# A change to a kernel

A Trainium2 kernel in raw Bass. Each change is traced through the code before it is run; then its result is given, and at the end why.

## The inputs

The reference program's inputs, by name, type and shape:

~~~text
L0_attn_hidden_states: float32 [8, 512, 128]
L0_attn_norm_w: float32 [128]
L0_attn_in_proj_w: float32 [128, 5152]
L0_attn_conv_w: float32 [3072, 4]
L0_attn_conv_b: float32 [3072]
L0_attn_dt_bias: float32 [32]
L0_attn_A_log: float32 [32]
L0_attn_D: float32 [32]
L0_attn_gate_norm_w: float32 [2048]
L0_attn_out_proj_w: float32 [2048, 128]
L0_ffn_ln1_g: float32 [128]
L0_ffn_ln1_b: float32 [128]
L0_ffn_w1: float32 [512, 128]
L0_ffn_b1: float32 [512]
L0_ffn_ln2_g: float32 [512]
L0_ffn_ln2_b: float32 [512]
L0_ffn_w2: float32 [128, 512]
L0_ffn_b2: float32 [128]
~~~

## The kernel

This version passes the check below. Parts that the changes do not touch are left out, as marked.

~~~python
from contextlib import ExitStack
import numpy as np
import concourse.bass as bass
from concourse import mybir
F32 = mybir.dt.float32
F32R = mybir.dt.float32r
BF16 = mybir.dt.bfloat16
ALU = mybir.AluOpType
ACT = mybir.ActivationFunctionType
AX_X = mybir.AxisListType.X
P = 128
NB, S, DM = 8, 512, 128
H, HP, G, NS, KW = 32, 64, 8, 64, 4
DI = H * HP
CH = S // P
NCH = NB * CH
UNITS, R = G // 2, 4
SLOTS = UNITS * R
TILES = 10
CONVS = 6
HID = 512
HT = HID // P
EPS = 1e-5
MAGIC = 1.5 * 2.0 ** 23
Z0, X0, B0, C0, DT0 = 0, DI, 2 * DI, 2 * DI + G * NS, 2 * DI + 2 * G * NS
DPROJ = DT0 + H
PLAN = [[2], [3, 4], [0, 1], [5]]
CONV_ORDER = [(q, t) for q in range(UNITS) for r in range(R) for t in PLAN[r]]
NCONV = len(CONV_ORDER)
def tap_numbers():
    found, n = {}, 0
    for q in range(UNITS):
        for r in range(R):
            for shift in range(1, KW):
                for t in PLAN[r]:
                    found[q, t, shift] = n
                    n += 1
    return found
TAP = tap_numbers()
NTAP = len(TAP)
LAG_SSD, LAG_M, LAG_STATE, LAG_Y, LAG_SUM, LAG_VAR, LAG_FACTOR, LAG_NORM, LAG_OUT = 4, 5, 6, 7, 8, 12, 13, 14, 15
SUM_SLOTS, QUANT_SLOTS, QUANT_END = (5, 6), (6, 7), 12
EARLY_STEPS = {12: -2, 13: -1, 14: 0}
XN_SLOT = 7
XO_SLOT = LAG_OUT
def back(b, n, lag):
    m = n - lag
    while m < 0:
        b, m = b - 1, m + SLOTS
    if isinstance(b, int) and not 0 <= b < NB:
        return None
    return b, m
def following(b):
    return None if isinstance(b, int) and b + 1 >= NB else b + 1
def misc_plan():
    plan = []
    for q in range(UNITS):
        for r in range(R):
            n = 4 * q + r
            plan.append((n, "xt", LAG_SSD, 0))
            plan.append((n, "s", LAG_STATE, 0))
            if r == 0:
                plan.append((n, "var", LAG_VAR, 0))
                plan += [(n, "cb", LAG_SSD, 0), (n, "cb", LAG_SSD, 1)]
            if r == 1:
                plan.append((n, "bt", LAG_M, 0))
                plan.append((n, "rbc", LAG_FACTOR, 0))
            if n == XO_SLOT:
                plan.append((n, "xo", SLOTS, 0))
            if n == XN_SLOT:
                plan.append((n, "xn", 0, 0))
    return plan
MISC = misc_plan()
PR_ORDER = [(0, 0), (0, 1), (1, 0), (0, 2), (1, 1), (0, 3), (1, 2), (1, 3)]
PIECE = NB * S // 4
ROOT_STEPS = (2, 10)
DT_STEPS = 16
def pr_rest_of(part, piece):
    return PR_ORDER.index((part, piece)) + 1
PROJ = [(4 * q + r, t) for q in range(UNITS) for r in range(R) for t in PLAN[r] + ["z"]]
assert len(PROJ) % 2 == 0
FIRST_BANKS = (0, 4, 1, 5, 6, 7)
def proj_position(n, t):
    return PROJ.index((n, t))
assert len(MISC) % 2 == 0
def log1p_series(degree=9):
    fit = np.polynomial.chebyshev.Chebyshev.interpolate(lambda x: np.log1p(0.5 + 0.5 * x) / (0.5 + 0.5 * x), degree)
    return [float(c) * 2.0 ** k for k, c in enumerate(np.polynomial.chebyshev.cheb2poly(fit.coef))]
def build(nc, hid_in, norm_w, in_w, conv_w, conv_b, dt_bias, a_log, d_skip, gnorm_w, out_w,
          ln1_g, ln1_b, w1, b1, ln2_g, ln2_b, w2, b2, out):
    ctx = ExitStack()
    with ctx:
        def sb(name, shape, dt=F32):
            return ctx.enter_context(nc.sbuf_tensor(name, shape, dt))
        def pb(name, shape, dt=F32):
            return ctx.enter_context(nc.psum_tensor(name, shape, dt))
        def sem(name):
            return ctx.enter_context(nc.semaphore(name))
# ... lines 99 to 124 left out
        dt_all = sb("dt_all", [P, NCH, H])
        da_parts = sb("da_parts", [96, NB * S], BF16)
        pr_parts = sb("pr_parts", [96, NB * S], BF16)
        xn_dram = nc.dram_tensor("xn_scratch", (P, NCH, DM), F32, kind="Internal").ap()
        res_dram = nc.dram_tensor("residual_scratch", (P, NCH, DM), F32, kind="Internal").ap()
        x1_dram = nc.dram_tensor("x1_scratch", (P, NCH, DM), F32, kind="Internal").ap()
# ... lines 131 to 140 left out
        xdt = sb("xdt", [P, 4, S])
# ... lines 142 to 154 left out
        def xn_of(ring, b):
            return ring[:, bass.ds(b % 2, 1), :].rearrange("p a s -> p (a s)")
        def chan_of(q, t):
            return 0 if t == 0 else 1 + (CONVS - 1) * (q % 2) + t - 1
        bank = [pb(f"bank{i}", [P, S]) for i in range(8)]
        proj_bank, bc_bank, misc_bank, y_bank, out_bank = bank[0:2], bank[2:4], bank[4:6], bank[6], bank[7]
        def tile_bank(b, n, t):
            if isinstance(b, int) and b == 0 and n < R:
                return bank[FIRST_BANKS[CONV_ORDER.index((0, t))]]
            return proj_bank[proj_position(n, t) % 2]
# ... lines 165 to 217 left out
        da_copied = sem("da_copied")
        pr_t = sem("pr_t")
        pr_split = sem("pr_split")
        wo_scaled = sem("wo_scaled")
        proj_ready = sem("proj_ready")
        z_ready = sem("z_ready")
        xnt_ready = sem("xnt_ready")
        staged = sem("staged")
        res_stored = sem("res_stored")
        xn_stored = sem("xn_stored")
        res_loaded = sem("res_loaded")
        x1_stored = sem("x1_stored")
        hi_done = sem("hi_done")
        lo_done = sem("lo_done")
        acc_init = sem("acc_init")
        tap = sem("tap")
        silu_done = sem("silu_done")
        gate_done = sem("gate_done")
        cb_ready = sem("cb_ready")
        cb_copied = sem("cb_copied")
        bt_ready = sem("bt_ready")
        bt_copied = sem("bt_copied")
        xt_ready = sem("xt_ready")
        xdt_done = sem("xdt_done")
        xw_done = sem("xw_done")
        bc_ready = sem("bc_ready")
        scanned = sem("scanned")
        cdec_done = sem("cdec_done")
        pend_done = sem("pend_done")
        m_done = sem("m_done")
        s_ready = sem("s_ready")
        hstep = sem("hstep")
        hbd_done = sem("hbd_done")
        y_ready = sem("y_ready")
        skipped = sem("skipped")
        gated_done = sem("gated_done")
        sq_done = sem("sq_done")
        ssum_step = sem("ssum_step")
        var_ready = sem("var_ready")
        var_copied = sem("var_copied")
        rstd_done = sem("rstd_done")
        rexp_done = sem("rexp_done")
        rbc_ready = sem("rbc_ready")
        rbc_copied = sem("rbc_copied")
        normed = sem("normed")
        out_copied = sem("out_copied")
        xo_ready = sem("xo_ready")
        x1_done = sem("x1_done")
        pr_scan = sem("pr_scan")
# ... lines 267 to 279 left out
        f_gelu = sem("f_gelu")
        f_hstats = sem("f_hstats")
        f_haggr = sem("f_haggr")
        f_heps = sem("f_heps")
        f_hr = sem("f_hr")
        f_nrm = sem("f_nrm")
        f_nt = sem("f_nt")
        f_ntcopy = sem("f_ntcopy")
        f_mm2 = sem("f_mm2")
        f_out = sem("f_out")
        f_stored = sem("f_stored")
        b1_load = sem("b1_load")
        b_load = sem("b_load")
        q_load = sem("q_load")
        q_ones = sem("q_ones")
        q_abs = sem("q_abs")
        q_tot = sem("q_tot")
        q_step = sem("q_step")
        q_t = sem("q_t")
        q_copied = sem("q_copied")
        def after(eng, s, per, b, i):
            if isinstance(b, int) and b * per + i + 1 <= 0:
                return
            eng.wait_ge(s, b * per + (i + 1))
        def raw_t(i):
            return work[:, 1024 * i:1024 * i + 1024].rearrange("p (c d) -> p c d", d=DM)
        qw, qt = conv[:, 0:2, :], conv[:, 2:4, :]
        ones = xn_stage[:, 0, :]
        qs = xn_stage[:, 1, :]
        fx = cbs[:, :, :].rearrange("p a (c d) -> p a c d", d=DM)
        fres = gflat.rearrange("p (c d) -> p c d", d=DM)
        fxn = xdt[:, 0, :].rearrange("p (c d) -> p c d", d=DM)
        fxt = xdt[:, 1, :]
        bias1 = xdt[:, 2, :]
        bias2 = xdt[:, 3, 0:DM]
        fh = gate[:, :, :]
        fge = lm[:, :, :, :].rearrange("p (k a) b s -> p k (a b) s", k=2)
        fnt = cdec[:, :, :]
        fst = xn_stage[:, 2:4, :].rearrange("p c d -> p (c d)")
        bn_x = fst[:, 0:6 * CH].rearrange("p (c k) -> p c k", k=6)
        mv_x = fst[:, 32:32 + 2 * CH].rearrange("p (c k) -> p c k", k=2)
        ve_x, r_x = fst[:, 48:48 + CH], fst[:, 64:64 + CH]
        bn_h = fst[:, 128:128 + 6 * CH].rearrange("p (c k) -> p c k", k=6)
        mv_h = fst[:, 160:160 + 2 * CH].rearrange("p (c k) -> p c k", k=2)
        ve_h, r_h = fst[:, 176:176 + CH], fst[:, 192:192 + CH]
        h_bank, nt_bank = (bank[1], bank[2], bank[6], bank[3]), (bank[4], bank[7])
        def ffn_steps(step, loop):
            step(1, 1, 0)
            with loop(1, NB // 2 - 1) as k:
                step(k * 2, 0, k)
                step(k * 2 + 1, 1, k)
            for i in range(NB - 2, NB + 2):
                step(i, i % 2, i // 2)
        def early(step, b, n):
            if b == NB and n in EARLY_STEPS:
                i = EARLY_STEPS[n]
                step(i, i % 2, i // 2)
        def there(i, shift):
            return not isinstance(i, int) or 0 <= i + shift < NB
        def reach(eng, s, value, per, more=0):
            if isinstance(value, int) and value * per + more <= 0:
                return
            eng.wait_ge(s, value * per + more)
        def tile_sources(q):
            found = []
            bsrc = raw_w2[:, P * q:P * q + P]
            csrc = raw_w2[:, G * NS + P * q:G * NS + P * q + P]
            found.append((0, (bsrc, lambda w: w[:, q, 0, :])))
            found.append((1, (csrc, lambda w: w[:, q, 1, :])))
            for t0, at in ((2, X0), (CONVS, Z0)):
                src = raw_w[:, at + 512 * q:at + 512 * q + 512].rearrange("p (a r d) -> p r a d", a=2, r=R)
                found.append((t0, (src, lambda w, t0=t0: w[:, q, t0:t0 + R, :].rearrange("p r (a d) -> p r a d", a=2))))
            return found
        NSMALL = 2 + 2 * UNITS * 4 + 4 + 4
        def misc_position(kind, n, k=0):
            return [j for j, x in enumerate(MISC) if x[0] == n and x[1] == kind][k]
        def misc_of(kind, n, k=0):
            return misc_bank[misc_position(kind, n, k) % 2][:, :]
        block = ctx.enter_context(nc.Block())
        @block.sync
        def _(sp):
# ... lines 361 to 367 left out
            with nc.allow_non_contiguous_dma(reason="small parameters"):
                sp.dma_start(dtb[:, :], dt_bias.rearrange("(o h) -> o h", o=1).broadcast_to([P, H])).then_inc(small_loaded, 16)
                sp.dma_start(alog[:, :], a_log.rearrange("(o h) -> o h", o=1).broadcast_to([P, H])).then_inc(small_loaded, 16)
                for a in range(2):
                    half = slice(HP * a, HP * a + HP)
                    for q in range(UNITS):
# ... lines 374 to 379 left out
                        sp.dma_start(dskip[half, R * q:R * q + R],
                                     d_skip.rearrange("(q a r) -> q a r", q=UNITS, a=2)[q, a:a + 1].broadcast_to([HP, R])).then_inc(small_loaded, 16)
                for t, at in ((0, DI), (1, DI + G * NS)):
                    sp.dma_start(cw[:, :, t, :], conv_w[at:at + G * NS].rearrange("(q p) k -> p q k", p=P)).then_inc(small_loaded, 16)
                    sp.dma_start(cb_bias[:, :, t], conv_b[at:at + G * NS].rearrange("(q p) -> p q", p=P)).then_inc(small_loaded, 16)
                sp.dma_start(fg1[:, :], ln1_g.rearrange("(p o) -> p o", o=1)).then_inc(small_loaded, 16)
                sp.dma_start(fb1[:, :], ln1_b.rearrange("(p o) -> p o", o=1)).then_inc(small_loaded, 16)
                sp.dma_start(fg2[:, :], ln2_g.rearrange("(t p) -> p t", p=P)).then_inc(small_loaded, 16)
                sp.dma_start(fb2[:, :], ln2_b.rearrange("(t p) -> p t", p=P)).then_inc(small_loaded, 16)
            for a in range(2):
                src = out_w.rearrange("(q a r p) d -> a p q r d", q=UNITS, a=2, r=R)[a]
                for q in range(UNITS):
                    sp.dma_start(w_out[HP * a:HP * a + HP, R * q:R * q + R, :], src[:, q]).then_inc(wo_loaded, 16)
            for i in range(4):
                sp.wait_ge(xn_done, i + 1)
# ... lines 395 to 400 left out
            def batch(b):
                if following(b) is not None:
                    sp.wait_ge(xnt_ready, b + 1)
                    sp.dma_start(xn_stage[:, :, :], xn_dram[:, bass.ds((b + 1) * CH, CH), :]).then_inc(staged, 16)
                if not (isinstance(b, int) and b == 0):
                    sp.wait_ge(x1_done, b)
                    sp.dma_start(x1_dram[:, bass.ds((b - 1) * CH, CH), :], r_stage[:, :, :]).then_inc(x1_stored, 16)
                    sp.wait_ge(x1_stored, b * 16)
                if not (isinstance(b, int) and b == NB):
                    sp.dma_start(r_stage[:, :, :], res_dram[:, bass.ds(b * CH, CH), :]).then_inc(res_loaded, 16)
            batch(0)
            with sp.Fori(1, NB - 1) as b:
# ... lines 413 to 417 left out
            def load(i, par):
                reach(sp, f_xn, i, CH, CH)
                sp.dma_start(fx[:, par, :, :], x1_dram[:, bass.ds((i + 2) * CH, CH), :]).then_inc(f_loaded[par], 16)
            def step(i, par, k):
                if there(i, 2) and not (isinstance(i, int) and i <= 1):
                    load(i, par)
            sp.wait_ge(m_done, NB * SLOTS)
            sp.wait_ge(y_ready, NB * SLOTS)
            for i in range(-2, 0):
                load(i, i % 2)
# ... lines 428 to 437 left out
        def _(gp):
# ... lines 439 to 461 left out
            for a in range(2):
                gp.wait_ge(consts, 12 + 3 * UNITS + a)
                gp.memset(blockones[HP * a:HP * a + HP, a:a + 1], 1.0).then_inc(consts, 1)
            gp.wait_ge(consts, 26)
            for i in range(4):
                gp.wait_ge(t_done, i + 1)
                gp.tensor_tensor(xg[i], xg[i], xc[i], ALU.add).then_inc(resid, 1)
            n_hi = 0
            for q in range(UNITS):
                for t0, src in tile_sources(q):
                    n_hi += 1
                    gp.wait_ge(whi, n_hi)
                    gp.tensor_tensor(src[1](w_lo), src[0], src[1](w_hi).bitcast(F32), ALU.subtract).then_inc(wlo, 1)
            gp.wait_ge(da_part, 3)
            gp.wait_ge(da_rest, 2)
            gp.memset(da_split[0:1, :], 0.0).then_inc(da_split_done, 1)
            gp.wait_ge(pr_rest, len(PR_ORDER))
            def slot(b, n):
                q, r = divmod(n, R)
                if back(b, n, LAG_NORM) is not None:
                    bb, m = back(b, n, LAG_NORM)
                    v = m // R
                    after(gp, rbc_copied, UNITS, bb, v)
                    after(gp, sq_done, SLOTS, bb, m)
                    gp.tensor_tensor(gated[:, v % 2, m % R, :], gated[:, v % 2, m % R, :], rbs[:, :], ALU.mult).then_inc(normed, 1)
                ssd = back(b, n, LAG_M)
                if ssd is not None:
                    bb, m = ssd
                    mq, mr = divmod(m, R)
                    after(gp, xdt_done, SLOTS, bb, m)
                    after(gp, scanned, 2 * SLOTS, bb, 2 * m + 1)
                    after(gp, s_ready, SLOTS, bb, m - 2)
                    for a in range(2):
                        ldec = (lm[:, mr, a, :].rearrange("p (c i) -> p c i", c=CH)[:, 0:CH - 1, P - 1:P]
                                .broadcast_to([P, CH - 1, HP]))
                        gp.tensor_tensor(xw[:, mr % 2, :, HP * a:HP * a + HP],
                                         xdt[:, mr, :].rearrange("p (c d) -> p c d", c=CH)[:, 0:CH - 1, HP * a:HP * a + HP],
                                         ldec, ALU.mult).then_inc(xw_done, 1)
                    after(gp, cb_copied, 2 * UNITS, bb, 2 * mq + 1)
                    after(gp, xw_done, 2 * SLOTS, bb, 2 * m + 1)
                    gp.tensor_tensor(lm[:, mr, :, :], lm[:, mr, :, :], cbs[:, :, :], ALU.mult).then_inc(m_done, 1)
                yy = back(b, n, LAG_SUM)
                if yy is not None and yy[1] % R > 0:
                    bb, m = yy
                    after(gp, sq_done, SLOTS, bb, m)
                    after(gp, ssum_step, 3 * UNITS, bb, 3 * (m // R) + m % R - 2)
                    gp.tensor_tensor(ssum[:, m // R % 2, :], ssum[:, m // R % 2, :], sq[:, :], ALU.add).then_inc(ssum_step, 1)
                if r == 0 and back(b, n, LAG_VAR) is not None:
                    bb, m = back(b, n, LAG_VAR)
                    v = m // R
                    after(gp, var_copied, UNITS, bb, v)
                    after(gp, rexp_done, UNITS, bb, v - 1)
                    gp.tensor_tensor(rtok[:, :], vtok[:, :], neghalf[:, 0:2 * CH], ALU.pow).then_inc(rstd_done, 1)
            def step(i, par, k):
# ... lines 516 to 527 left out
                if there(i, -1):
                    if isinstance(i, int) and i == 1:
                        gp.wait_ge(b_load, 32)
                    rest = fres[:, bass.ds((i - 1) * CH, CH), :]
                    gp.tensor_tensor(rest, rest, bias2[:, :].unsqueeze(1).broadcast_to([P, CH, DM]), ALU.add).then_inc(f_xb, 1)
            for n in range(SLOTS):
# ... lines 534 to 544 left out
        def _(act):
# ... lines 546 to 551 left out
            for b in range(NB):
                if b == 1:
                    act.wait_ge(w2_loaded, 32)
                    act.activation(raw_w2, raw_w2, ACT.Copy, scale=nw[:, :]).then_inc(w_norm, 1)
                act.wait_ge(xn_t, b + 1)
                if b >= 2:
                    act.wait_ge(dt_mm, b - 1)
                act.activation(xn_cm[b % 2][:, :], bank[b % 2][:, :], ACT.Copy).then_inc(xn_copied, 1)
            act.wait_ge(xnt_ready, 1)
            act.activation(xn_hi[:, 0, :], bank[6][:, :], ACT.Copy).then_inc(hi_done, 1)
            act.wait_ge(dt_raw, 2)
            act.activation(wk[1], wk[0], ACT.Abs).then_inc(raw_parts, 1)
            act.wait_ge(raw_parts, 1)
            act.activation(wk[1], wk[1], ACT.Exp, scale=-1.0).then_inc(dtstep_a, 1)
            act.wait_ge(dt_aux, 2)
            act.activation(aexp[:, :, :], aexp[:, :, :], ACT.Exp).then_inc(dtstep_a, 1)
            act.wait_ge(w_loaded, 16)
            act.activation(raw_w, raw_w, ACT.Copy, scale=nw[:, :]).then_inc(w_norm, 1)
            act.wait_ge(w_norm, 2)
            for q in range(UNITS):
                for t0, src in tile_sources(q):
                    act.activation(src[1](w_hi), src[0], ACT.Copy).then_inc(whi, 1)
            act.wait_ge(wo_loaded, 16 * 2 * UNITS)
            act.wait_ge(small_loaded, NSMALL * 16)
            for k in range(SLOTS):
                act.activation(w_out[:, k, :], w_out[:, k, :], ACT.Copy, scale=gnw[:, k:k + 1]).then_inc(wo_scaled, 1)
            act.wait_ge(dtstep_v, DT_STEPS)
            act.activation(wk[4], wk[4], ACT.Exp, scale=-1.0).then_inc(dtstep_a, 1)
            act.wait_ge(dtstep_a, 3)
            act.wait_ge(xn_stored, 64)
            parts = da_split.rearrange("p (c k h) -> p c k h", k=3, h=H)
            def da_copy(k):
                act.wait_ge(da_rest, k)
                act.activation(parts[:, :, k, :], (wk[4], wk[2], wk[3])[k].rearrange("p (c h) -> p c h", h=H), ACT.Copy).then_inc(da_part, 1)
            def pr_copies(high, mid):
                if high is not None:
                    act.wait_ge(pr_scan, (high + 1) * 2 * CH)
                    act.activation(pr_parts[0:H, PIECE * high:PIECE * (high + 1)], prod[:, PIECE * high:PIECE * (high + 1)], ACT.Copy).then_inc(pr_high, 1)
                if mid is not None:
                    act.wait_ge(pr_rest, pr_rest_of(0, mid))
                    tok = slice(PIECE * mid, PIECE * (mid + 1))
                    act.activation(pr_parts[H:2 * H, tok], prod_rest[:, tok], ACT.Copy).then_inc(pr_mid, 1)
                    act.wait_ge(pr_mid, mid + 1)
                    act.activation(prod[:, tok], pr_parts[H:2 * H, tok], ACT.Copy).then_inc(pr_back, 1)
            def da_rows(i):
                act.wait_ge(da_t, i + 1)
                act.activation(da_parts[:, S * i:S * i + S], bank[6 + i % 2][0:96, 0:S // 2].bitcast(BF16), ACT.Copy).then_inc(da_copied, 1)
            da_copy(0)
            pr_copies(0, None)
# ... lines 601 to 606 left out
            def slot(b, n):
                q, r = divmod(n, R)
                real = not (isinstance(b, int) and b == NB)
                st = back(b, n, LAG_STATE + 1)
                if st is not None:
                    bb, m = st
                    after(act, hstep, 3 * SLOTS, bb, 3 * m + 2)
                    after(act, y_ready, SLOTS, bb, m - 2)
                    for a in range(2):
                        half = slice(HP * a, HP * a + HP)
                        act.activation(hbd[half, m % 2, :, half], hpk[half, m % 2, :, :], ACT.Copy).then_inc(hbd_done, 1)
                if real:
                    for t in PLAN[r]:
                        ci = CONV_ORDER.index((q, t))
                        after(act, proj_ready, NCONV, b, ci)
                        after(act, silu_done, NCONV, b, ci - 4)
                        act.activation(conv[:, ci % 4, :], tile_bank(b, n, t)[:, :], ACT.Identity,
                                       scale=cw[:, q, t, KW - 1:KW], bias=cb_bias[:, q, t:t + 1]).then_inc(acc_init, 1)
                prev = back(b, n, 1)
                if prev is not None:
                    bb, m = prev
                    pq, prr = divmod(m, R)
                    for t in PLAN[prr]:
                        i = CONV_ORDER.index((pq, t))
                        after(act, tap, NTAP, bb, TAP[pq, t, KW - 1])
                        if t == 0:
                            after(act, bt_ready, UNITS, bb, pq - 1)
                            after(act, cb_ready, 2 * UNITS, bb, 2 * (pq - 1) + 1)
                        elif t == 1:
                            after(act, cdec_done, SLOTS, bb, 4 * (pq - 2) + 3)
                        else:
                            after(act, skipped, SLOTS, bb, 4 * (pq - 2) + t - 2)
                        act.activation(chan[:, chan_of(pq, t), :], conv[:, i % 4, :], ACT.Silu).then_inc(silu_done, 1)
                yy = back(b, n, LAG_SUM)
                if yy is not None:
                    bb, m = yy
                    after(act, gated_done, SLOTS, bb, m)
                    v = m // R
                    if m % R == 0:
                        after(act, var_ready, UNITS, bb, v - 2)
                        after(act, ssum_step, 3 * UNITS, bb, 3 * v - 1)
                        dst = ssum[:, v % 2, :]
                    else:
                        after(act, ssum_step, 3 * UNITS, bb, 3 * v + m % R - 2)
                        dst = sq[:, :]
                    act.activation(dst, gated[:, v % 2, m % R, :], ACT.Square).then_inc(sq_done, 1)
                if r == 1 and back(b, n, LAG_FACTOR) is not None:
                    bb, m = back(b, n, LAG_FACTOR)
                    v = m // R
                    after(act, rstd_done, UNITS, bb, v)
                    after(act, rbc_ready, UNITS, bb, v - 1)
                    act.activation(rexp[:, :, :], rtok[:, :].unsqueeze(2).broadcast_to([P, 2 * CH, HP]), ACT.Copy).then_inc(rexp_done, 1)
                ssd = back(b, n, LAG_SSD)
                if n == XN_SLOT and following(b) is not None:
                    after(act, xnt_ready, 1, b, 1)
                    act.activation(xn_of(xn_hi, following(b)), misc_of("xn", n), ACT.Copy).then_inc(hi_done, 1)
                if n == XO_SLOT - 1 and back(b, n, SLOTS) is not None:
                    bb, _ = back(b, n, SLOTS)
                    after(act, out_step, SLOTS, bb, SLOTS - 1)
                    after(act, xo_ready, 1, bb, -1)
                    act.activation(ocm[:, :], out_bank[:, :], ACT.Copy).then_inc(out_copied, 1)
                if r == 0 and back(b, n, LAG_VAR) is not None:
                    bb, m = back(b, n, LAG_VAR)
                    v = m // R
                    after(act, var_ready, UNITS, bb, v)
                    after(act, rstd_done, UNITS, bb, v - 1)
                    act.activation(vtok[:, :], misc_of("var", n)[:, 0:2 * CH], ACT.Identity, scale=1.0 / (DI // G),
                                   bias=eps_c[:, 0:1]).then_inc(var_copied, 1)
                if r == 1 and back(b, n, LAG_M) is not None:
                    bb, m = back(b, n, LAG_M)
                    v = m // R
                    after(act, bt_ready, UNITS, bb, v)
                    after(act, s_ready, SLOTS, bb, m - 1)
                    act.activation(bt[:, :, :], misc_of("bt", n).rearrange("p (c d) -> p c d", c=CH), ACT.Copy).then_inc(bt_copied, 1)
                if ssd is not None:
                    bb, m = ssd
                    after(act, z_ready, SLOTS, bb, m)
                    after(act, gated_done, SLOTS, bb, m - 4)
                    act.activation(gate[:, m % R, :], proj_bank[proj_position(n, "z") % 2][:, :], ACT.Silu).then_inc(gate_done, 1)
                if r == 0 and ssd is not None:
                    bb, m = ssd
                    v = m // R
                    for a in range(2):
                        after(act, cb_ready, 2 * UNITS, bb, 2 * v + a)
                        after(act, m_done, SLOTS, bb, m - 1)
                        act.activation(cbs[:, a, :], misc_of("cb", n, a), ACT.Copy).then_inc(cb_copied, 1)
                if r == 1 and back(b, n, LAG_FACTOR) is not None:
                    bb, m = back(b, n, LAG_FACTOR)
                    v = m // R
                    after(act, rbc_ready, UNITS, bb, v)
                    after(act, normed, SLOTS, bb, 4 * v - 1)
                    act.activation(rbs[:, :], misc_of("rbc", n), ACT.Copy).then_inc(rbc_copied, 1)
            def step(i, par, k):
                if there(i, 0):
# ... lines 701 to 710 left out
                if there(i, 2):
                    reach(act, f_t, i, 1, 3)
                    reach(act, f_mm1, i, CH, 2 * CH)
                    act.activation(fxt, bank[0][:, :], ACT.Identity, scale=fg1[:, :], bias=fb1[:, :]).then_inc(f_tcopy, 1)
                if there(i, -2):
                    reach(act, f_out, i, 1, -1)
                    act.dma_start(out_v[bass.ds(i - 2, 1)].rearrange("b p c d -> p (b c) d"),
                                  fres[:, bass.ds((i - 2) * CH, CH), :]).then_inc(f_stored, 16)
            slot(0, 0)
            for i in range(NB):
                da_rows(i)
                if i == 0:
                    pr_copies(None, 3)
            act.wait_ge(pr_rest, len(PR_ORDER))
            for n in range(1, SLOTS):
                slot(0, n)
# ... lines 727 to 729 left out
            for b in (NB - 1, NB):
                for n in range(SLOTS):
# ... lines 732 to 736 left out
                    if (b, n) == (NB, QUANT_END):
                        for k in range(2):
                            act.wait_ge(q_t, k + 1)
                            act.activation((w1t, w2t)[k][:, :], bank[2 + k][:, :], ACT.Copy).then_inc(q_copied, 1)
                    early(step, b, n)
            act.wait_ge(xo_ready, NB)
# ... lines 743 to 745 left out
        def _(dve):
            V = nc.vector
# ... lines 748 to 761 left out
            def rchain(ins):
                nonlocal step
                step += 1
                ins.then_inc(rstep_v, 1)
                dve.wait_ge(rstep_v, step)
# ... lines 767 to 782 left out
            def scaled(out, i, factor):
                return V.tensor_tensor(out, xc[i], factor[:, 8 * i:8 * i + 8].unsqueeze(2).broadcast_to([P, 8, DM]), ALU.mult)
# ... lines 785 to 794 left out
            def chain(ins):
                nonlocal step
                step += 1
                ins.then_inc(dtstep_v, 1)
                dve.wait_ge(dtstep_v, step)
# ... lines 800 to 824 left out
            def da_left(k):
                dve.wait_ge(da_part, k + 1)
                V.tensor_tensor(wk[2 + k].rearrange("p (c h) -> p c h", h=H), wk[(4, 2)[k]].rearrange("p (c h) -> p c h", h=H),
                                parts[:, :, k, :], ALU.subtract).then_inc(da_rest, 1)
            def products(piece):
                for i in (2 * piece, 2 * piece + 1):
                    dve.wait_ge(pr_t, i + 1)
                    for c in range(CH):
                        at = S * i + P * c
                        V.tensor_tensor_scan(prod[:, at:at + P], bank[2 + i % 2][0:H, P * c:P * c + P], zeros[:, :], 1.0,
                                             ALU.mult, ALU.add).then_inc(pr_scan, 1)
            def left(k, piece):
                tok = slice(PIECE * piece, PIECE * (piece + 1))
                if k == 0:
                    dve.wait_ge(pr_high, piece + 1)
                    V.tensor_tensor(prod_rest[:, tok], prod[:, tok], pr_parts[0:H, tok], ALU.subtract).then_inc(pr_rest, 1)
                else:
                    dve.wait_ge(pr_back, piece + 1)
                    V.tensor_tensor(pr_parts[2 * H:3 * H, tok], prod_rest[:, tok], prod[:, tok], ALU.subtract).then_inc(pr_rest, 1)
# ... lines 844 to 849 left out
            left(0, 0)
            da_left(1)
            products(2)
            left(0, 1)
            left(1, 0)
            products(3)
            left(0, 2)
            left(1, 1)
            left(0, 3)
            left(1, 2)
            def slot(b, n):
                q, r = divmod(n, R)
                real = not (isinstance(b, int) and b == NB)
                ssd, state, yy = back(b, n, LAG_SSD), back(b, n, LAG_STATE), back(b, n, LAG_Y)
                def scans():
                    bb, m = ssd
                    after(dve, y_ready, SLOTS, bb, m - 4)
                    for a in range(2):
                        after(dve, bc_ready, 3 * SLOTS, bb, 3 * m + a)
                        V.tensor_tensor_scan(lm[:, m % R, a, :], bc_bank[(3 * m + a) % 2][:, :], ident4[:, :], 0.0,
                                             ALU.mult, ALU.add).then_inc(scanned, 1)
                def x_times_dt():
                    bb, m = ssd
                    mq, mr = divmod(m, R)
                    after(dve, xt_ready, SLOTS, bb, m)
                    dt_b = (dt_all[:, bass.ds(bb * CH, CH), 8 * mq + mr:8 * mq + mr + 5:4]
                            .unsqueeze(3).broadcast_to([P, CH, 2, HP]))
                    V.tensor_tensor(xdt[:, mr, :].rearrange("p (c a d) -> p c a d", c=CH, a=2),
                                    misc_of("xt", n).rearrange("p (c a d) -> p c a d", c=CH, a=2),
                                    dt_b, ALU.mult).then_inc(xdt_done, 1)
                def taps(shift):
                    for t in PLAN[r]:
                        ci = CONV_ORDER.index((q, t))
                        if shift == 1:
                            after(dve, acc_init, NCONV, b, ci)
                        else:
                            after(dve, tap, NTAP, b, TAP[q, t, shift - 1])
                        V.scalar_tensor_tensor(out=conv[:, ci % 4, shift:S], in0=tile_bank(b, n, t)[:, 0:S - shift],
                                               scalar=cw[:, q, t, KW - 1 - shift:KW - shift],
                                               in1=conv[:, ci % 4, shift:S], op0=ALU.mult, op1=ALU.add).then_inc(tap, 1)
                def state_step(c):
                    bb, m = state
                    sbank = misc_of("s", n)
                    if c == 0:
                        after(dve, s_ready, SLOTS, bb, m)
                        after(dve, hbd_done, 2 * SLOTS, bb, 2 * (m - 2) + 1)
                        V.tensor_copy(hpk[:, m % 2, 0, :], sbank[:, 0:NS]).then_inc(hstep, 1)
                    else:
                        after(dve, hstep, 3 * SLOTS, bb, 3 * m + c - 1)
                        V.scalar_tensor_tensor(out=hpk[:, m % 2, c, :], in0=hpk[:, m % 2, c - 1, :],
                                               scalar=pend[:, m % R, c:c + 1], in1=sbank[:, NS * c:NS * c + NS],
                                               op0=ALU.mult, op1=ALU.add).then_inc(hstep, 1)
                def chunk_products():
                    bb, m = ssd
                    after(dve, bc_ready, 3 * SLOTS, bb, 3 * m + 2)
                    V.tensor_copy(pend[:, m % R, :].unsqueeze(2),
                                  bc_bank[(3 * m + 2) % 2][:, :].rearrange("p (c i) -> p c i", c=CH)[:, :, P - 1:P]).then_inc(pend_done, 1)
                def decay_c():
                    bb, m = ssd
                    if m % R == 0:
                        after(dve, silu_done, NCONV, bb, CONV_ORDER.index((m // R, 1)))
                    V.tensor_tensor(cdec[:, m % R, :], bc_bank[(3 * m + 2) % 2][:, :], chan[:, chan_of(m // R, 1), :],
                                    ALU.mult).then_inc(cdec_done, 1)
                def skip():
                    bb, m = yy
                    v, mr = divmod(m, R)
                    after(dve, y_ready, SLOTS, bb, m)
                    after(dve, out_step, SLOTS, bb, m - 8)
                    V.scalar_tensor_tensor(out=gated[:, v % 2, mr, :], in0=chan[:, chan_of(v, 2 + mr), :],
                                           scalar=dskip[:, m:m + 1], in1=y_bank[:, :],
                                           op0=ALU.mult, op1=ALU.add).then_inc(skipped, 1)
                def times_gate():
                    bb, m = yy
                    v, mr = divmod(m, R)
                    after(dve, gate_done, SLOTS, bb, m)
                    after(dve, skipped, SLOTS, bb, m)
                    V.tensor_tensor(gated[:, v % 2, mr, :], gated[:, v % 2, mr, :], gate[:, mr, :],
                                    ALU.mult).then_inc(gated_done, 1)
# ... lines 928 to 960 left out
                if n == XO_SLOT and back(b, n, SLOTS) is not None:
# ... lines 962 to 964 left out
                    xs = r_stage[:, :, :]
                    V.tensor_tensor(xs, misc_of("xo", n).rearrange("p (c d) -> p c d", d=DM), xs, ALU.add).then_inc(x1_done, 1)
            def step(i, par, k):
                def last_aggr(mv, bn, s):
                    V.bn_aggr(mv[:, CH - 1, :], bn[:, CH - 1, :]).then_inc(s, 1)
# ... lines 970 to 1011 left out
                def result():
                    if there(i, -2):
                        reach(dve, f_mm2, i, 1, -1)
                        reach(dve, f_xb, i, 1, -1)
                        place = fres[:, bass.ds((i - 2) * CH, CH), :]
                        V.tensor_tensor(place, bank[5][:, :].rearrange("p (c d) -> p c d", d=DM), place, ALU.add).then_inc(f_out, 1)
                def normalise_hidden():
                    if there(i, -1):
                        reach(dve, f_hr, i, 1)
                        for c in range(CH):
                            V.tensor_scalar(fge[:, 1 - par, c, :], fge[:, 1 - par, c, :], mv_h[:, c, 0:1], r_h[:, c:c + 1],
                                            ALU.subtract, ALU.mult).then_inc(f_nrm, 1)
# ... lines 1024 to 1038 left out
                def qchain(ins):
                    nonlocal qn
                    qn += 1
                    ins.then_inc(q_step, 1)
                    dve.wait_ge(q_step, qn)
# ... lines 1044 to 1067 left out
        def _(pe):
            MM, TR = nc.tensor.matmul, nc.tensor.transpose
            pe.wait_ge(consts, 26)
            def transpose_xn(src, dst):
                for c in range(CH):
                    last = TR(dst[:, P * c:P * c + P], src[:, c, :], ident)
                last.then_inc(xnt_ready, 1)
            def dt_products(b):
                pe.wait_ge(xn_copied, b + 1)
                pe.wait_ge(w_norm, 1)
                for c in range(CH):
                    at = H * (CH * (b % 4) + c)
                    last = MM(bank[2 + b // 4][:, at:at + H], xn_cm[b % 2][:, P * c:P * c + P], w_dt, start=True, stop=True)
                last.then_inc(dt_mm, 1)
            for b in range(NB):
# ... lines 1083 to 1094 left out
            for i in range(NB):
                if i >= 2:
                    pe.wait_ge(pr_scan, CH * (i - 1))
                for c in range(CH):
                    at = (CH * i + c) * H
                    last = TR(bank[2 + i % 2][0:H, P * c:P * c + P], wk[4][:, at:at + H], ident)
                last.then_inc(pr_t, 1)
            pe.wait_ge(wlo, 4 * UNITS)
            pe.wait_ge(wo_scaled, SLOTS)
            def misc_free(b, n, kind, k=0):
                at = misc_position(kind, n, k)
                bb = b
                while True:
                    at -= 2
                    if at < 0:
                        at, bb = at + len(MISC), bb - 1
                        if isinstance(bb, int) and bb < 0:
                            return
                    pn, pkind, lag, pk = MISC[at]
                    who = back(bb, pn, lag) if pkind != "xn" else following(bb)
                    if who is not None:
                        break
                if pkind == "xn":
                    after(pe, lo_done, 1, who, 0)
                    return
                wb, wm = who
                if pkind == "cb":
                    after(pe, cb_copied, 2 * UNITS, wb, 2 * (wm // R) + pk)
                elif pkind == "bt":
                    after(pe, bt_copied, UNITS, wb, wm // R)
                elif pkind == "xt":
                    after(pe, xdt_done, SLOTS, wb, wm)
                elif pkind == "s":
                    after(pe, hstep, 3 * SLOTS, wb, 3 * wm + 2)
                elif pkind == "var":
                    after(pe, var_copied, UNITS, wb, wm // R)
                elif pkind == "rbc":
                    after(pe, rbc_copied, UNITS, wb, wm // R)
                elif pkind == "xo":
                    after(pe, x1_done, 1, wb, 0)
            def proj_free(b, i):
                bb = b
                while True:
                    i -= 2
                    if i < 0:
                        i, bb = i + len(PROJ), bb - 1
                        if isinstance(bb, int) and bb < 0:
                            return
                    pn, pt = PROJ[i]
                    who = back(bb, pn, LAG_SSD if pt == "z" else 0)
                    if who is not None:
                        break
                if pt == "z":
                    after(pe, gate_done, SLOTS, *who)
                else:
                    after(pe, tap, NTAP, bb, TAP[pn // R, pt, KW - 1])
            def project(b, n, t, who):
                q = n // R
                bb, m = who
                if isinstance(b, int) and b == 0 and n < R:
                    out_b = tile_bank(b, n, t)[:, :]
                else:
                    proj_free(b, proj_position(n, t))
                    out_b = proj_bank[proj_position(n, t) % 2][:, :]
                tile = (m // R, CONVS + m % R) if t == "z" else (q, t)
                wh, wl = w_hi[:, tile[0], tile[1], :], w_lo[:, tile[0], tile[1], :]
                if (q, t) == CONV_ORDER[0]:
# ... lines 1162 to 1164 left out
                MM(out_b, wh, lo, start=False, stop=False)
                MM(out_b, wl, hi, start=False, stop=True).then_inc(z_ready if t == "z" else proj_ready, 1)
            def spread(bb, m, k):
                i = 3 * m + k
                pm, pk = divmod(i - 2, 3)
                if pk < 2:
                    after(pe, scanned, 2 * SLOTS, bb, 2 * pm + pk)
                else:
                    after(pe, cdec_done, SLOTS, bb, pm)
                if isinstance(bb, int) and (bb, m, k) == (0, 0, 0):
                    pe.wait_ge(pr_rest, len(PR_ORDER))
                first = (0, P, HP)[k]
                MM(bc_bank[i % 2][:, :], sel[:, m, first:first + P], (pr_parts if k == 2 else da_parts)[:, bass.ds(bb * S, S)],
                   start=True, stop=True).then_inc(bc_ready, 1)
            def slot(b, n):
                q, r = divmod(n, R)
                real = not (isinstance(b, int) and b == NB)
                ssd = back(b, n, LAG_SSD)
                if isinstance(b, int) and (b, n) == (0, R):
                    pe.wait_ge(tap, NTAP // UNITS)
                if ssd is not None:
# ... lines 1186 to 1189 left out
                    for c in range(CH):
                        last = TR(misc_of("xt", n)[:, P * c:P * c + P], chan[:, chan_of(mq, 2 + mr), P * c:P * c + P], ident)
                    last.then_inc(xt_ready, 1)
                if real:
                    for t in PLAN[r]:
# ... lines 1195 to 1217 left out
                if yy is not None:
# ... lines 1219 to 1224 left out
                    for c in range(CH):
# ... lines 1226 to 1228 left out
                        for a in range(2):
                            half = slice(HP * a, HP * a + HP)
                            last = MM(y_bank[half, tok], xdt[:, mr, P * c + HP * a:P * c + HP * a + HP], lm[:, mr, a, tok],
                                      start=(c == 0), stop=True)
                    last.then_inc(y_ready, 1)
                if r == 0 and back(b, n, LAG_VAR) is not None:
                    bb, m = back(b, n, LAG_VAR)
# ... lines 1236 to 1343 left out
_INS = ["L0_attn_hidden_states", "L0_attn_norm_w", "L0_attn_in_proj_w", "L0_attn_conv_w", "L0_attn_conv_b",
# ... lines 1345 to 1347 left out
def kernel(**inputs):
# ... lines 1349 to 1353 left out
    for name in _INS:
        a = _np.ascontiguousarray(inputs[name])
        arrays[f"in_{name}"] = a
        args.append(nc.dram_tensor(f"in_{name}", a.shape, mybir.dt.from_np(a.dtype), kind="ExternalInput").ap())
    out = nc.dram_tensor("out_tokens", (NB, S, DM), F32, kind="ExternalOutput").ap()
# ... lines 1359 to 1362 left out
~~~

## The check

Each version is built for the chip and then run in the instruction-level simulator with its race detector on. The run must end, and the outputs must be finite and agree with the reference within bounds. A version can fail by a data race, a semaphore race, a deadlock, NaN or inf, wrong values, a read of memory that it has not written, or a refusal by the build. The simulator fills memory that was never written with NaN and refuses most reads of bytes that still belong to an earlier tile.

## Change 1, to the kernel above

~~~diff
--- before.py
+++ after.py
@@ -43,6 +43,7 @@
 EARLY_STEPS = {12: -2, 13: -1, 14: 0}
 XN_SLOT = 7
 XO_SLOT = LAG_OUT
+XDT_ACT = (3,)
 def back(b, n, lag):
     m = n - lag
     while m < 0:
@@ -239,6 +240,7 @@
         bt_copied = sem("bt_copied")
         xt_ready = sem("xt_ready")
         xdt_done = sem("xdt_done")
+        xdt_act = sem("xdt_act")
         xw_done = sem("xw_done")
         bc_ready = sem("bc_ready")
         scanned = sem("scanned")
@@ -301,6 +303,13 @@
             if isinstance(b, int) and b * per + i + 1 <= 0:
                 return
             eng.wait_ge(s, b * per + (i + 1))
+        def xdt_there(eng, b, m):
+            u, r = divmod(m, R)
+            if r in XDT_ACT:
+                after(eng, xdt_act, 2 * CH * UNITS * len(XDT_ACT), b, 2 * CH * (u * len(XDT_ACT) + XDT_ACT.index(r) + 1) - 1)
+            else:
+                mine = [k for k in range(R) if k not in XDT_ACT]
+                after(eng, xdt_done, UNITS * len(mine), b, u * len(mine) + mine.index(r))
         def raw_t(i):
             return work[:, 1024 * i:1024 * i + 1024].rearrange("p (c d) -> p c d", d=DM)
         qw, qt = conv[:, 0:2, :], conv[:, 2:4, :]
@@ -488,7 +497,7 @@
                 if ssd is not None:
                     bb, m = ssd
                     mq, mr = divmod(m, R)
-                    after(gp, xdt_done, SLOTS, bb, m)
+                    xdt_there(gp, bb, m)
                     after(gp, scanned, 2 * SLOTS, bb, 2 * m + 1)
                     after(gp, s_ready, SLOTS, bb, m - 2)
                     for a in range(2):
@@ -637,6 +646,17 @@
                         else:
                             after(act, skipped, SLOTS, bb, 4 * (pq - 2) + t - 2)
                         act.activation(chan[:, chan_of(pq, t), :], conv[:, i % 4, :], ACT.Silu).then_inc(silu_done, 1)
+                ssd = back(b, n, LAG_SSD)
+                if ssd is not None and r in XDT_ACT:
+                    bb, m = ssd
+                    after(act, xt_ready, SLOTS, bb, m)
+                    after(act, y_ready, SLOTS, bb, m - 4)
+                    for c in range(CH):
+                        for a in range(2):
+                            at = P * c + HP * a
+                            head = 8 * (m // R) + 4 * a + r
+                            dt_h = dt_all[:, bass.ds(bb * CH + c, 1), head:head + 1].rearrange("p c h -> p (c h)")
+                            act.activation(xdt[:, r, at:at + HP], misc_of("xt", n)[:, at:at + HP], ACT.Copy, scale=dt_h).then_inc(xdt_act, 1)
                 yy = back(b, n, LAG_SUM)
                 if yy is not None:
                     bb, m = yy
@@ -656,7 +676,6 @@
                     after(act, rstd_done, UNITS, bb, v)
                     after(act, rbc_ready, UNITS, bb, v - 1)
                     act.activation(rexp[:, :, :], rtok[:, :].unsqueeze(2).broadcast_to([P, 2 * CH, HP]), ACT.Copy).then_inc(rexp_done, 1)
-                ssd = back(b, n, LAG_SSD)
                 if n == XN_SLOT and following(b) is not None:
                     after(act, xnt_ready, 1, b, 1)
                     act.activation(xn_of(xn_hi, following(b)), misc_of("xn", n), ACT.Copy).then_inc(hi_done, 1)
@@ -871,6 +890,8 @@
                 def x_times_dt():
                     bb, m = ssd
                     mq, mr = divmod(m, R)
+                    if mr in XDT_ACT:
+                        return
                     after(dve, xt_ready, SLOTS, bb, m)
                     dt_b = (dt_all[:, bass.ds(bb * CH, CH), 8 * mq + mr:8 * mq + mr + 5:4]
                             .unsqueeze(3).broadcast_to([P, CH, 2, HP]))
@@ -1123,7 +1144,7 @@
                 elif pkind == "bt":
                     after(pe, bt_copied, UNITS, wb, wm // R)
                 elif pkind == "xt":
-                    after(pe, xdt_done, SLOTS, wb, wm)
+                    xdt_there(pe, wb, wm)
                 elif pkind == "s":
                     after(pe, hstep, 3 * SLOTS, wb, 3 * wm + 2)
                 elif pkind == "var":
~~~

### Trace

1. The diff, hunk by hunk.
 - `XDT_ACT = (3,)` names the residues whose xdt tile moves engine.
 - `xdt_act` is a new semaphore.
 - `xdt_there` picks `xdt_act` or `xdt_done` with a new count.
 - gp's wait in the `LAG_M` part becomes `xdt_there(gp, bb, m)`.
 - ACT gains eight activations per slot with r = 3: `misc_of("xt", n)` in, `xdt[:, 3, ...]` out, scale from `dt_all`.
 - The line `ssd = back(b, n, LAG_SSD)` on ACT moves up.
 - DVE's `x_times_dt` returns early for mr = 3.
 - PE's `misc_free` for "xt" uses `xdt_there`.

2. Counts. Is every wait reachable and exact? `xdt_done` is now raised for r = 0, 1, 2, three per unit, 12 per batch. `mine` is [0, 1, 2]; the wait is b*12 + 3u + r + 1. For b=0, m=0 that is 1; for b=3, m=6 (u=1, r=2) it is 36+3+2+1 = 42, and DVE has raised 36 + 6 = 42 by then. For b=7, m=14 it is 84+9+2+1 = 96 = 8*12. `xdt_act` has per = 2*4*4*1 = 32 and i = 8*(u+1) - 1, so the wait is 32b + 8(u+1). First (m=3): 8. Middle (b=3, m=7): 112, which is 96 + 16. Last (b=7, m=15): 256. Eight increments per tile, all from ACT in order; the wait demands all eight of the tile, and each semaphore has one incrementing engine. The counts agree.

3. Which residue does ACT test? `r in XDT_ACT` uses r of n, while DVE tests mr of m. LAG_SSD = 4 is a multiple of R, so r = mr, at the wrap too: n=3 gives m = -1, which becomes 15 of b-1, with mr = 3. At b = NB, n=3 gives (7, 15); n=7 gives b=8 as an integer, so `back` returns None. No tile is computed twice or skipped.

4. Values. DVE's layout is "p (c a d)" with heads `8*mq+mr : +5 : 4`, that is 8mq+mr and 8mq+mr+4. ACT's `at = P*c + HP*a` and `head = 8*(m//R) + 4*a + r` select the same column blocks and heads. The largest head is 24+4+3 = 31 of 32; the largest chunk is 7*4+3 = 31 of 32. Copy with a per-partition scale forms scale*in, as `scale=nw[:, :]` does elsewhere. The Trainium skill's ScalarE page gives fp32 internal compute and [128,1] pointer operands for scale, so the product is unchanged.

5. Is the operand legal? Input is PSUM fp32, output SBUF fp32, 64 columns; ScalarE reads PSUM. The scale is `dt_all[:, bass.ds(...), head:head+1].rearrange("p c h -> p (c h)")`, shape [128,1,1] becoming [128,1]. Inside Fori its offset is a runtime value. Merging two singleton dims, strides 32 and 1, addresses one element whatever the stride. `xn_of` merges a runtime slice of one, though there the dims are contiguous. No printed line passes a scale at a runtime offset, so this point stays with the builder and carries some residual risk.

6. Does ACT see `dt_all` written? The writer is in left-out DVE lines. ACT waits `dtstep_v >= DT_STEPS` before the loops, and the DVE chain waits each step before continuing. ACT also waits `pr_rest >= 8`, which DVE can raise only after its later work. The exact step that writes `dt_all` is not shown; what is printed puts ACT's first xdt in slot 7, far behind that chain.

7. Overwriting `xdt[:, 3, :]`. Earlier readers are gp's xw and PE's y product of m-4. ACT waits `after(act, y_ready, SLOTS, bb, m - 4)`. For m=3, b=0 the count is 0 and the wait is dropped, rightly. For m=7 it is y_ready >= 4, so the y product for m=3 is complete. For m=3, b=1 it is 16 - 1 + 1 = 16, tile 15 of batch 0. gp's xw read precedes its `m_done`, which gp raises after waiting `xw_done` for both halves. PE's y reads the `lm` product, so m_done must precede it; the wait itself is in left-out lines 1219 to 1224. On the old path the scans' `y_ready` wait protected the same write.

8. New readers. gp waits all eight before xw. PE's y product reads xdt too. Its own waits are left out; ordering through gp is xdt_act, xw, m_done, y. Could an unprinted wait still use `xdt_done` with SLOTS? The final count is now 96, so such a wait would hang. No printed line has one, and the two printed users are both converted.

9. The PSUM bank. The next tenant of the "xt" bank is two entries on in MISC, and `misc_free` waits `xdt_there(pe, wb, wm)` for it. At n=3 the entries are xt, s, so the tenant is slot 4's xt. At n=7 it is xn; at n=15 it is xo in the plan. DVE reads "s" from the neighbouring entry, in the other bank. Each PE write follows the ACT reads, so no two engines meet in the bank there.

10. Can this hang? ACT in slot n with r = 3 now blocks on `xt_ready` before Square and gate. PE issues xt first in slot n, before the projections. The r=3 xt waits for the r=2 xt, two entries back: `xdt_done` from DVE slot n-1. Its source chan was silued by ACT in slot m+1 = n-3. To reach slot n, PE must finish slot n-1, whose needs are ACT, gp and DVE work of slots up to n-1: gate_done and sq_done of n-1 precede ACT's slot n.
 `y_ready` for m-4 is PE slot m-4+7 = n-1; its hbd comes from ACT slot (m-4)+7 = n-1 as well, and its m_done from gp slot n-3. Nothing moved behind the new block is needed by them.

11. The same-slot tenants. At n=7, PE's xn waits for ACT's xdt in slot 7, and ACT sits behind acc_init for t=5, which needs slot 7's projection. PE's projections are printed immediately after xt, before the y part; xn's exact line is left out, but no misc entry except xt appears before the projections. ACT then reaches silu of slot 6, which needs DVE taps of slot 6, and then xdt; its own xn copy comes after. At n=15 PE's xo follows likewise, and `out_copied` came from ACT in slot 14. There is no cycle in the printed lines.

12. Lost order from the removed DVE work. gp waits `scanned` explicitly and keeps that wait. In `silu` the chan overwrite waits `skipped`, which follows y, which PE issues after xt. Reuse of `xdt[:, 3]` as `bias2` comes after sp's waits on m_done and y_ready at NB*SLOTS = 128, as far as printed. Moving `ssd` up changes no value, since later uses read the same name.

13. Weighing. Counts, layout, bank release and slot order hold. The riskiest new access is ACT's write of `xdt[:, 3, ...]` over the tile PE read one slot earlier, closed by `after(act, y_ready, SLOTS, bb, m - 4)`. What remains is the runtime-offset scale operand and unprinted waits. The forecast is a pass.

Verdict before the run: it passes the check (chance of passing: 77 in 100).

### Result

The version failed with a data race.

~~~text
PsumBankConflict: PSUM bank conflict (core 0): PE WRITE(bank5) and the earlier Activation READ(bank5) both use PSUM bank 5, partitions 0-31, and nothing orders them: the earlier instruction is Activation instruction #196 and engine PE is only synchronized with Activation instructions through #186.
Prior Instruction I-1684 : ACT Activation out=[dt.float32@xdt_set+1984:[[2048, 128], [1, 64]]] in=[dt.float32@bank5_set+448:[[512, 128], [1, 64]], 0, dt.float32@dt_all_set+119:[[1024, 128], [1, 1]], 0] func=ActivationFunctionType.Copy  update:S[xdt_act]++1
Current Instruction I-6879 :  PE Matmult wait:S[x1_done]>=R[PE_tmp_6831] out=[dt.float32@bank5_set:[[512, 64], [1, 64]]] in=[dt.float32@xw_set:[[768, 128], [1, 64]], dt.float32@bt_set:[[512, 128], [1, 64]]] start_tensor_calc=True stop_tensor_calc=True tile_size=(128, 64) tile_position=(0, 0) 
~~~

## Trying a fix

ACT's read at `bank5+448` with scale `dt_all+119` is chunk 3, head 23: batch 0, m = 11, slot 15. In `MISC` its "xt" is entry 51, the idle "xo" 53, and the next batch's "s", the PE write, entry 1. With a loop-register b, `back(b - 1, 15, SLOTS)` never returns None, so `misc_free` stops at "xo"; at b = 1 its `x1_done` wait asks for 0 and skips "xt". DVE's xdt was likely covered through the t = 2 projection's `tap` wait; the added activation follows `acc_init` on ACT, so that does not cover it. The repair must make PE wait for entry 51 as well. The "xo" branch is the place, since no other printed entry reaches back two batches.

~~~diff
--- before.py
+++ after.py
@@ -1153,4 +1153,5 @@
                     after(pe, rbc_copied, UNITS, wb, wm // R)
                 elif pkind == "xo":
+                    xdt_there(pe, *back(bb, XO_SLOT, LAG_SSD))
                     after(pe, x1_done, 1, wb, 0)
             def proj_free(b, i):
~~~

At b = 1 the new wait is `xdt_act` >= 24, exactly the eight reads each of m = 3, 7 and 11 in batch 0, so the PE write follows #196. Later it is 32(b - 1) + 24, already implied by the real "xo". ACT raises it in slot 15 from work PE issued by then, so no cycle appears, and `xdt_act` has one raising engine. The runtime-offset scale and unprinted waits remain the risk, as a second race might have been hidden. Chance of passing: 86 in 100.

The patched version passed the check.

The pass confirms that the added `xdt_there` wait orders the reported PE write after ACT's reads; the patched version was not run on a chip. It cures the fault and leaves the change whole. On the first trip PE holds that "s" until the reads end; on later trips the real "xo" already implies the wait. The printed lines show no other place to mend. That `tap` covered the old DVE reads is a guess, marked "likely".

## Why change 1 failed

The hole stood in the passing kernel, where PE's other waits on DVE, `hstep` and `tap`, likely covered it. By the Trainium skill's PSUM page, a TensorE write against a ScalarE read in one bank and quadrant at the same time raises `PSUM_COLLISION` and corrupts reads, so unordered accesses can give wrong data on a chip (not run).

The trace in hindsight. Step 9 went wrong: "At n=15 it is xo in the plan", then "Each PE write follows the ACT reads". It took the plan's next tenant as the real one, and never evaluated `misc_free` for position 1 on the first trip. The printed `back`, which rejects only integers, and `after`, which drops only integer values, show the gap. The printed `sp.Fori(1, NB - 1)` shows batch 1 as the first trip of SP's loop. PE's loop and the line that issues "s" are left out, so that PE's loop starts at batch 1 too is inferred; the message shows only that the `x1_done` wait takes its value from a register.

Step 11's "At n=15 PE's xo follows likewise" is false for batch 0 for the same reason. Step 13 then named the `xdt` overwrite as the riskiest access, and its "Counts, layout, bank release and slot order hold" is false for the bank release. The counts in step 2 recount correctly. The runtime-offset scale of step 5 was built, and the patched version passed with it; the scale in the message itself is batch 0's, at a fixed offset.

To carry over. When a PSUM reader moves to another engine, evaluate the bank's release wait on the first trip of the symbolic loop, including tenants absent in the previous batch. A wait for 0 there may have been covered only by other waits on the old engine.
